# Limiting the number of indirect row gathers in flight on the GpSimd queue, in the attention phase and the edge-message phase

A Trainium2 kernel in raw Bass, reviewed for correctness before it was run.

## The reference

~~~python
import numpy as np
import jax
import jax.numpy as jnp
def _softmax(x, axis=-1):
    return jax.nn.softmax(x, axis=axis)
def _gelu(x):
    return jax.nn.gelu(x, approximate=True)
def _silu(x):
    return jax.nn.silu(x)
def _sigmoid(x):
    return jax.nn.sigmoid(x)
def _layernorm(x, axis=-1, eps=1e-05):
    m = jnp.mean(x, axis=axis, keepdims=True)
    v = jnp.var(x, axis=axis, keepdims=True)
    return (x - m) / jnp.sqrt(v + eps)
def _scatter_add(tgt, idx, src, axis=0):
    return tgt.at[idx].add(src)
def _segment_sum(src, seg, n):
    return jax.ops.segment_sum(src, seg, n)
kernel_name = 'mk_gnn_ffn_d2_gnn_r8_9b8248'
def setup_inputs(seed: int=0):
    np.random.seed(seed)
    _w = jnp.asarray
    def _rec_inputs():
        import jax
        import jax.numpy as jnp
        _gk = jax.random.key(seed)
        x = -0.0003713 + 1 * jax.random.normal(jax.random.fold_in(_gk, 1), (6250, 256), jnp.float32)
        src = jax.random.randint(jax.random.fold_in(_gk, 2), (100000,), 0, 6250, jnp.int32)
        dst = jnp.minimum((6250 * jax.random.uniform(jax.random.fold_in(_gk, 3), (100000,)) ** 2.0).astype(jnp.int32), 49999)
        _o = jnp.argsort(dst, stable=True)
        src = src[_o]
        dst = dst[_o]
        edge_attr_128 = -5.16925e-05 + 1.00005 * jax.random.normal(jax.random.fold_in(_gk, 11), (100000, 128), jnp.float32)
        return (x, src, dst, edge_attr_128)
    x, src, dst, edge_attr_128 = _rec_inputs()
    def _L0_gnn_setup():
        import jax, jax.numpy as jnp
        import numpy as np
        N_NODES = 6250
        N_EDGES = 200000
        H_SIZE = 256
        HEADS = 8
        HEAD_DIM = H_SIZE // HEADS
        NEG_SLOPE = 0.2
        key = jax.random.key(seed)
        k_x, k_e, k_w, k_as, k_ad, k_b = jax.random.split(key, 6)
        x = jax.random.normal(k_x, (N_NODES, H_SIZE), dtype=jnp.float32)
        edge_index = jax.random.randint(k_e, (2, N_EDGES), 0, N_NODES, dtype=jnp.int64)
        scale = 1.0 / np.sqrt(H_SIZE)
        W = jax.random.normal(k_w, (H_SIZE, HEADS, HEAD_DIM), dtype=jnp.float32) * scale
        att_src = jax.random.normal(k_as, (HEADS, HEAD_DIM), dtype=jnp.float32) * scale
        att_dst = jax.random.normal(k_ad, (HEADS, HEAD_DIM), dtype=jnp.float32) * scale
        bias = jnp.zeros((H_SIZE,), dtype=jnp.float32)
        return {'x': x, 'edge_index': edge_index, 'W': W, 'att_src': att_src, 'att_dst': att_dst, 'bias': bias}
    _L0_gnn_all = _L0_gnn_setup()
    _L0_gnn_in = {k: v for k, v in _L0_gnn_all.items() if k in ('W', 'att_src', 'att_dst', 'bias')}
    del _L0_gnn_all
    def _L0_ffn_setup():
        import jax, jax.numpy as jnp
        import numpy as np
        E = 8
        K = 2
        D = 256
        H = 512
        DOUT = 256
        EPS = 1e-05
        key = jax.random.key(seed)
        ks = jax.random.split(key, 9)
        s = 0.02
        return {'x': jax.random.normal(ks[0], (4, 1024, D), jnp.float32), 'gamma': 1.0 + 0.05 * jax.random.normal(ks[1], (D,), jnp.float32), 'beta': 0.05 * jax.random.normal(ks[2], (D,), jnp.float32), 'Wr': 0.01 * jax.random.normal(ks[3], (D, E), jnp.float32), 'br': jnp.zeros((E,), jnp.float32), 'W1': s * jax.random.normal(ks[4], (E, D, H), jnp.float32), 'b1': s * jax.random.normal(ks[5], (E, H), jnp.float32), 'W2': s * jax.random.normal(ks[6], (E, H, DOUT), jnp.float32), 'b2': s * jax.random.normal(ks[7], (E, DOUT), jnp.float32)}
    _L0_ffn_all = _L0_ffn_setup()
    _L0_ffn_in = {k: v for k, v in _L0_ffn_all.items() if k in ('gamma', 'beta', 'Wr', 'br', 'W1', 'b1', 'W2', 'b2')}
    del _L0_ffn_all
    def _L1_gnn_setup():
        import jax, jax.numpy as jnp
        import numpy as np
        N_NODES = 6250
        N_EDGES = 100000
        IN_DIM = 256
        OUT_DIM = 256
        EDGE_DIM = 128
        BN_EPS = 1e-05
        key = jax.random.key(seed)
        ks = jax.random.split(key, 10)
        s = lambda d: 1.0 / np.sqrt(d)
        return {'x': jax.random.normal(ks[0], (N_NODES, IN_DIM), dtype=jnp.float32), 'edge_index': jax.random.randint(ks[1], (2, N_EDGES), 0, N_NODES, dtype=jnp.int64), 'edge_attr': jax.random.normal(ks[2], (N_EDGES, EDGE_DIM), dtype=jnp.float32), 'W_edge': jax.random.uniform(ks[3], (EDGE_DIM, IN_DIM), jnp.float32, -s(EDGE_DIM), s(EDGE_DIM)), 'b_edge': jnp.zeros((IN_DIM,), jnp.float32), 'W1': jax.random.uniform(ks[4], (IN_DIM, OUT_DIM), jnp.float32, -s(IN_DIM), s(IN_DIM)), 'b1': jnp.zeros((OUT_DIM,), jnp.float32), 'W2': jax.random.uniform(ks[5], (OUT_DIM, OUT_DIM), jnp.float32, -s(OUT_DIM), s(OUT_DIM)), 'b2': jnp.zeros((OUT_DIM,), jnp.float32), 'eps': jnp.float32(0.0), 'gamma': jnp.ones((OUT_DIM,), jnp.float32), 'beta': jnp.zeros((OUT_DIM,), jnp.float32)}
    _L1_gnn_all = _L1_gnn_setup()
    _L1_gnn_in = {k: v for k, v in _L1_gnn_all.items() if k in ('W_edge', 'b_edge', 'W1', 'b1', 'W2', 'b2', 'eps', 'gamma', 'beta')}
    del _L1_gnn_all
    def _L1_ffn_setup():
        import jax, jax.numpy as jnp
        import numpy as np
        E, D, H, TOP_K = (6, 256, 256, 2)
        ROUTER_H = D // 2
        key = jax.random.key(seed)
        ks = jax.random.split(key, 12)
        s = 1.0 / np.sqrt(D)
        sh = 1.0 / np.sqrt(H)
        sr = 1.0 / np.sqrt(ROUTER_H)
        return {'features': jax.random.normal(ks[0], (8, 512, D), dtype=jnp.float32), 'router_w1': jax.random.uniform(ks[1], (D, ROUTER_H), jnp.float32, -s, s), 'router_b1': jnp.zeros((ROUTER_H,), jnp.float32), 'router_w2': jax.random.uniform(ks[2], (ROUTER_H, E), jnp.float32, -sr, sr), 'router_b2': jnp.zeros((E,), jnp.float32), 'expert_w1': jax.random.uniform(ks[3], (E, D, H), jnp.float32, -s, s), 'expert_b1': jnp.zeros((E, H), jnp.float32), 'expert_w2': jax.random.uniform(ks[4], (E, H, H), jnp.float32, -sh, sh), 'expert_b2': jnp.zeros((E, H), jnp.float32), 'expert_w3': jax.random.uniform(ks[5], (E, H, D), jnp.float32, -sh, sh), 'expert_b3': jnp.zeros((E, D), jnp.float32)}
    _L1_ffn_all = _L1_ffn_setup()
    _L1_ffn_in = {k: v for k, v in _L1_ffn_all.items() if k in ('router_w1', 'router_b1', 'router_w2', 'router_b2', 'expert_w1', 'expert_b1', 'expert_w2', 'expert_b2', 'expert_w3', 'expert_b3')}
    del _L1_ffn_all
    return {'x': x, 'src': src, 'dst': dst, 'edge_attr_128': edge_attr_128, 'L0_gnn_W': _L0_gnn_in['W'], 'L0_gnn_att_src': _L0_gnn_in['att_src'], 'L0_gnn_att_dst': _L0_gnn_in['att_dst'], 'L0_gnn_bias': _L0_gnn_in['bias'], 'L0_ffn_gamma': _L0_ffn_in['gamma'], 'L0_ffn_beta': _L0_ffn_in['beta'], 'L0_ffn_Wr': _L0_ffn_in['Wr'], 'L0_ffn_br': _L0_ffn_in['br'], 'L0_ffn_W1': _L0_ffn_in['W1'], 'L0_ffn_b1': _L0_ffn_in['b1'], 'L0_ffn_W2': _L0_ffn_in['W2'], 'L0_ffn_b2': _L0_ffn_in['b2'], 'L1_gnn_W_edge': _L1_gnn_in['W_edge'], 'L1_gnn_b_edge': _L1_gnn_in['b_edge'], 'L1_gnn_W1': _L1_gnn_in['W1'], 'L1_gnn_b1': _L1_gnn_in['b1'], 'L1_gnn_W2': _L1_gnn_in['W2'], 'L1_gnn_b2': _L1_gnn_in['b2'], 'L1_gnn_eps': _L1_gnn_in['eps'], 'L1_gnn_gamma': _L1_gnn_in['gamma'], 'L1_gnn_beta': _L1_gnn_in['beta'], 'L1_ffn_router_w1': _L1_ffn_in['router_w1'], 'L1_ffn_router_b1': _L1_ffn_in['router_b1'], 'L1_ffn_router_w2': _L1_ffn_in['router_w2'], 'L1_ffn_router_b2': _L1_ffn_in['router_b2'], 'L1_ffn_expert_w1': _L1_ffn_in['expert_w1'], 'L1_ffn_expert_b1': _L1_ffn_in['expert_b1'], 'L1_ffn_expert_w2': _L1_ffn_in['expert_w2'], 'L1_ffn_expert_b2': _L1_ffn_in['expert_b2'], 'L1_ffn_expert_w3': _L1_ffn_in['expert_w3'], 'L1_ffn_expert_b3': _L1_ffn_in['expert_b3']}
def reference(x, src, dst, edge_attr_128, L0_gnn_W, L0_gnn_att_src, L0_gnn_att_dst, L0_gnn_bias, L0_ffn_gamma, L0_ffn_beta, L0_ffn_Wr, L0_ffn_br, L0_ffn_W1, L0_ffn_b1, L0_ffn_W2, L0_ffn_b2, L1_gnn_W_edge, L1_gnn_b_edge, L1_gnn_W1, L1_gnn_b1, L1_gnn_W2, L1_gnn_b2, L1_gnn_eps, L1_gnn_gamma, L1_gnn_beta, L1_ffn_router_w1, L1_ffn_router_b1, L1_ffn_router_w2, L1_ffn_router_b2, L1_ffn_expert_w1, L1_ffn_expert_b1, L1_ffn_expert_w2, L1_ffn_expert_b2, L1_ffn_expert_w3, L1_ffn_expert_b3):
    import jax
    import jax.numpy as jnp
    def _L0_gnn_ref(x, edge_index, W, att_src, att_dst, bias):
        import jax, jax.numpy as jnp
        import numpy as np
        N_NODES = 6250
        N_EDGES = 200000
        H_SIZE = 256
        HEADS = 8
        HEAD_DIM = H_SIZE // HEADS
        NEG_SLOPE = 0.2
        N = x.shape[0]
        h = jnp.einsum('nf,fhd->nhd', x, W)
        a_src = jnp.sum(h * att_src, axis=-1)
        a_dst = jnp.sum(h * att_dst, axis=-1)
        src = edge_index[0]
        dst = edge_index[1]
        e = jax.nn.leaky_relu(a_src[src] + a_dst[dst], NEG_SLOPE)
        e_max = jax.ops.segment_max(e, dst, num_segments=N)
        e_exp = jnp.exp(e - e_max[dst])
        denom = jax.ops.segment_sum(e_exp, dst, num_segments=N)
        alpha = e_exp / (denom[dst] + 1e-16)
        msg = h[src] * alpha[:, :, None]
        out = jax.ops.segment_sum(msg, dst, num_segments=N)
        out = out.reshape(N, -1) + bias
        return jax.nn.relu(out)
    def _L0_ffn_ref(x, gamma, beta, Wr, br, W1, b1, W2, b2):
        import jax, jax.numpy as jnp
        import numpy as np
        E = 8
        K = 2
        D = 256
        H = 512
        DOUT = 256
        EPS = 1e-05
        mu = jnp.mean(x, axis=-1, keepdims=True)
        var = jnp.mean(jnp.square(x - mu), axis=-1, keepdims=True)
        xn = (x - mu) * jax.lax.rsqrt(var + EPS) * gamma + beta
        logits = jnp.einsum('bsd,de->bse', xn, Wr) + br
        top_vals, top_idx = jax.lax.top_k(logits, K)
        w = jax.nn.softmax(top_vals, axis=-1)
        w_full = jnp.einsum('bsk,bske->bse', w, jax.nn.one_hot(top_idx, E, dtype=w.dtype))
        y = jnp.zeros(x.shape[:-1] + (DOUT,), x.dtype)
        for e in range(E):
            h = jax.nn.gelu(jnp.einsum('bsd,dh->bsh', xn, W1[e]) + b1[e], approximate=False)
            y_e = jnp.einsum('bsh,hd->bsd', h, W2[e]) + b2[e]
            y = y + y_e * w_full[..., e, None]
        return y
    def _L1_gnn_ref(x, edge_index, edge_attr, W_edge, b_edge, W1, b1, W2, b2, eps, gamma, beta):
        import jax, jax.numpy as jnp
        import numpy as np
        N_NODES = 6250
        N_EDGES = 100000
        IN_DIM = 256
        OUT_DIM = 256
        EDGE_DIM = 128
        BN_EPS = 1e-05
        src, dst = (edge_index[0], edge_index[1])
        e = edge_attr @ W_edge + b_edge
        msg = jax.nn.relu(x[src] + e)
        agg = jax.ops.segment_sum(msg, dst, num_segments=x.shape[0])
        h = (1.0 + eps) * x + agg
        h = jax.nn.relu(h @ W1 + b1) @ W2 + b2
        mean = jnp.mean(h, axis=0)
        var = jnp.var(h, axis=0)
        h = (h - mean) * jax.lax.rsqrt(var + BN_EPS) * gamma + beta
        return jax.nn.relu(h)
    def _L1_ffn_ref(features, router_w1, router_b1, router_w2, router_b2, expert_w1, expert_b1, expert_w2, expert_b2, expert_w3, expert_b3):
        import jax, jax.numpy as jnp
        import numpy as np
        E, D, H, TOP_K = (6, 256, 256, 2)
        ROUTER_H = D // 2
        rh = jax.nn.relu(features @ router_w1 + router_b1)
        expert_logits = jax.nn.softmax(rh @ router_w2 + router_b2, axis=-1)
        top_w, top_i = jax.lax.top_k(expert_logits, TOP_K)
        routing_weights = jax.nn.softmax(top_w, axis=-1)
        h1 = jax.nn.relu(jnp.einsum('bsd,edh->bseh', features, expert_w1) + expert_b1)
        h2 = jax.nn.relu(jnp.einsum('bseh,ehf->bsef', h1, expert_w2) + expert_b2)
        expert_out = jnp.einsum('bsef,efo->bseo', h2, expert_w3) + expert_b3
        sel = jnp.take_along_axis(expert_out, top_i[:, :, :, None], axis=2)
        combined = jnp.sum(sel * routing_weights[..., None], axis=2)
        return combined
    edge_index = jnp.stack([src, dst])
    x = x + _L0_gnn_ref(_layernorm(x, axis=-1), edge_index, L0_gnn_W, L0_gnn_att_src, L0_gnn_att_dst, L0_gnn_bias)
    x = x + _L0_ffn_ref(_layernorm(x, axis=-1)[None], L0_ffn_gamma, L0_ffn_beta, L0_ffn_Wr, L0_ffn_br, L0_ffn_W1, L0_ffn_b1, L0_ffn_W2, L0_ffn_b2)[0]
    x = x + _L1_gnn_ref(_layernorm(x, axis=-1), edge_index, edge_attr_128, L1_gnn_W_edge, L1_gnn_b_edge, L1_gnn_W1, L1_gnn_b1, L1_gnn_W2, L1_gnn_b2, L1_gnn_eps, L1_gnn_gamma, L1_gnn_beta)
    x = x + _L1_ffn_ref(_layernorm(x, axis=-1)[None], L1_ffn_router_w1, L1_ffn_router_b1, L1_ffn_router_w2, L1_ffn_router_b2, L1_ffn_expert_w1, L1_ffn_expert_b1, L1_ffn_expert_w2, L1_ffn_expert_b2, L1_ffn_expert_w3, L1_ffn_expert_b3)[0]
    return x
_drawn_inputs = setup_inputs
def setup_inputs(seed=0):
    import zlib
    import numpy as np
    out = dict(_drawn_inputs(seed))
    spreads = {'L0_gnn_bias': (0.0, 0.1),
     'L0_ffn_br': (0.0, 0.1),
     'L1_gnn_b_edge': (0.0, 0.1),
     'L1_gnn_b1': (0.0, 0.691),
     'L1_gnn_b2': (0.0, 0.8),
     'L1_gnn_gamma': (1.0, 0.2),
     'L1_gnn_beta': (0.0, 0.1),
     'L1_ffn_router_b1': (0.0, 0.1),
     'L1_ffn_router_b2': (0.0, 0.1),
     'L1_ffn_expert_b1': (0.0, 0.8),
     'L1_ffn_expert_b2': (0.0, 0.377),
     'L1_ffn_expert_b3': (0.0, 0.1)}
    factors = {'L0_gnn_att_dst': 2.929,
     'L0_ffn_gamma': 5.658,
     'L0_ffn_beta': 4.869,
     'L0_ffn_b1': 8.0,
     'L0_ffn_b2': 3.366}
    for name, (base, spread) in spreads.items():
        noise = np.random.default_rng([zlib.crc32(name.encode()), seed]).standard_normal(out[name].shape)
        drawn = base * np.exp(spread * noise) if base else spread * noise
        out[name] = jnp.asarray(drawn.astype(out[name].dtype))
    for name, factor in factors.items():
        out[name] = (out[name] * factor).astype(out[name].dtype)
    return out
~~~

## The kernel before

This version passed the check below.

Parts that the change does not touch are left out, as marked.

~~~python
import concourse.bass as bass
from concourse import mybir
from contextlib import ExitStack
fp32 = mybir.dt.float32
bf16 = mybir.dt.bfloat16
i32 = mybir.dt.int32
i16 = mybir.dt.int16
u32 = mybir.dt.uint32
ALU = mybir.AluOpType
ACT = mybir.ActivationFunctionType
AX = mybir.AxisListType
P = 128
N = 6250
D = 256
KD = D // P
E = 100000
HEADS = 8
HD = D // HEADS
NEG_SLOPE = 0.2
ED = 128
EPS = 1e-5
BIG = 1e30
NT = -(-N // P)
FULL_T = N // P
TAIL = N - FULL_T * P
CB = 8
EB = CB * P
NB = -(-E // EB)
NCH = NB * CB
LAST_E = E - (NB - 1) * EB
CQ = -(-NCH // P)
LAST_ROWS = NCH - (CQ - 1) * P
COUNT_AT, FURTHER_AT = 6, 12
BODIES_FIELD = 255
FIELD, FURTHER_FIELD = 63, (1 << 14) - 1
HC = CB // 2
BQ = P // CB
GT = 4
NG = NT // GT
GN = GT * P
ET = 2
EN = ET * P
PARTS = 3
EN_BITS = EN.bit_length() - 1
RT = 7
NR = NT // RT
XW = D + 2
REGION = NT * P + GN
HW = HD + 1
MSG = HEADS * HW
SC = 2 * CB
NS = NCH // SC
SLOTS = 4
PT = PARTS * 2 * HEADS
VW = P + HEADS
AHEAD = 10
class Mem:
    pass
def new_semaphore(nc, mem, ctx, name):
    s = ctx.enter_context(nc.semaphore(name))
    mem.used.append(s)
    return s
def gather_semaphore(nc, mem, name):
    return mem.top.enter_context(nc.semaphore(name))
# ... lines 65 to 91 left out
def phase_front(nc, mem, a):
    WN = MSG + HEADS
    XB, HB_ = 2, 2
    with ExitStack() as ctx:
        sb = lambda n, s, d=fp32: ctx.enter_context(nc.sbuf_tensor(f"fr_{n}", s, d))
        pb = lambda n, s: ctx.enter_context(nc.psum_tensor(f"fr_{n}", s, fp32))
        sem = lambda n: new_semaphore(nc, mem, ctx, f"fr_{n}")
# ... lines 99 to 119 left out
        W = sb("W", [P, KD, WN])
# ... lines 121 to 145 left out
        HALVES = ((0, GT), (GT, RT - GT))
# ... lines 147 to 149 left out
        QUADS = [(of, q, min(4, CQ - q)) for of in range(2) for q in range(0, CQ, 4)]
        @block.gpsimd
        def _(pool):
# ... lines 153 to 166 left out
            pool.wait_ge(made, 7)
            pool.memset(mem.perm[:, :, 0:P].rearrange("p w (h c) -> p w h c", c=SC)[:, :, :, 0], 0.0).then_inc(made, 1)
            pool.iota(mem.iota_row[:, :], pattern=[[1, P]], base=0, channel_multiplier=0,
                      allow_small_or_imprecise_dtypes=True).then_inc(made, 1)
# ... lines 171 to 220 left out
        def _(dve):
# ... lines 222 to 310 left out
            for w, op in ((0, ALU.min), (1, ALU.max)):
                ins = v.tensor_reduce(mm[:, w, :], ps_m[0:CQ, w, :].rearrange("q (b c) -> q b c", c=CB), AX.X, op)
            ins.then_inc(ev, 1)
            dve.wait_ge(ev, 1)
# ... lines 315 to 325 left out
            for h in range(2):
                at = slice(h * HEADS // 2, (h + 1) * HEADS // 2)
                v.tensor_copy(chain_rows[:, 0, at, 1:SC], any_end[:, 0, 0:SC - 1].unsqueeze(1)
                              .to_broadcast([NS, HEADS // 2, SC - 1])).then_inc(ends_step, 1)
                v.tensor_copy(chain_rows[:, 1, at, 1:SC], any_end[:, 1, SC - 1:0:-1].unsqueeze(1)
                              .to_broadcast([NS, HEADS // 2, SC - 1])).then_inc(ends_step, 1)
            v.tensor_copy(flags[:, 0:1], any_end[:, 0, SC - 1:SC]).then_inc(ends_step, 1)
            v.tensor_copy(flags[:, 1:2], any_end[:, 1, 0:1]).then_inc(ends_step, 1)
            take(3)
# ... lines 335 to 416 left out
        def _(act):
# ... lines 418 to 448 left out
            def take(n, h, u, t0, nt):
                s = n % HB_
                if h == 0 and n >= HB_:
                    act.wait_ge(h_stored[s], 16 * (n // HB_))
                    act.wait_ge(a_taken, n - HB_ + 1)
                if h == 0 and n + 1 < NR:
                    scaled_room(n + 1)
                for j in range(nt):
# ... lines 457 to 459 left out
                    if n + 1 < NR:
                        scaled(n + 1, t0 + j)
                    if h == 1 and j == 0 and n + 1 < NR:
                        turned(*halves[u + 1])
            root(0)
# ... lines 465 to 469 left out
            for n, h, u, t0, nt in halves:
                if h == 0 and u + 1 < len(halves):
                    turned(*halves[u + 1])
                if h == 1 and n + 2 < NR:
                    root(n + 2)
                take(n, h, u, t0, nt)
# ... lines 476 to 484 left out
def bodies(eng, do):
# ... lines 486 to 489 left out
    do(NB - 1, 1, NB // 2 - 1)
def cols(tensor, at, n):
    return tensor[:, at:at + n] if isinstance(at, int) else tensor[:, bass.ds(at, n)]
def chunks(tensor, at, n):
    return tensor[:, at:at + n, :] if isinstance(at, int) else tensor[:, bass.ds(at, n), :]
def last_plus(n, b):
    return not isinstance(b, int) or b + n < NB
def gather_rows(pool, mem, msg, landed, k, j):
    c, s = k * SC + j, k % SLOTS
    pool.indirect_dma_start(msg[:, s, j, :], None, mem.h_table[:, :],
                            bass.IndirectOffsetOnAxis(ap=mem.src_idx[:, c:c + 1].bitcast(u32), axis=0)).then_inc(landed[s], 16)
def phase_node_scores(nc, mem, msg, landed):
    with ExitStack() as ctx:
        sb = lambda n, s, d=fp32: ctx.enter_context(nc.sbuf_tensor(f"ns_{n}", s, d))
        sem = lambda n: new_semaphore(nc, mem, ctx, f"ns_{n}")
# ... lines 505 to 515 left out
        ps = ctx.enter_context(nc.psum_tensor("ns_ps", [P, 2 * 512], fp32))
        ps_e = ctx.enter_context(nc.psum_tensor("ns_pse", [P, 512], fp32))
        ps_n = ctx.enter_context(nc.psum_tensor("ns_psn", [P, 512], fp32))
# ... lines 519 to 523 left out
        STEPS = 5
# ... lines 525 to 531 left out
        def _(pool):
            for j in range(AHEAD):
                gather_rows(pool, mem, msg, landed, 0, j)
        @block.scalar
        def _(act):
# ... lines 537 to 541 left out
        def _(dve):
            nc.vector.memset(best_src[:, :, :], -BIG).then_inc(start, 1)
            dve.wait_ge(start, 1)
            def body(b):
                first, count, before = pairs_loop(dve, mem, b)
                for j in range(CB):
                    c = b * CB + j
                    nc.vector.tensor_copy(ends[:, 0, :], cols(mem.src_idx, c, 1).to_broadcast([P, P])).then_inc(ends_ready, 1)
                    nc.vector.tensor_copy(ends[:, 1, :], cols(mem.dst_e, c, 1).to_broadcast([P, P])).then_inc(ends_ready, 1)
# ... lines 551 to 565 left out
                    with dve.Fori(0, count) as r:
                        q, t = before * CB + count * j + r, tile_of(first, r)
                        dve.wait_ge(taken, c + 1)
                        nc.vector.tensor_scalar(inside[:, :], end_rows[:, 1, :], col(mem.node_id, t), None,
# ... lines 570 to 592 left out
                if k < PARTS - 1:
                    nc.vector.tensor_tensor(rest[:, k, :, :], left, part, ALU.subtract).then_inc(split, 1)
                    dve.wait_ge(split, 2 * k + 5)
                    left = rest[:, k, :, :]
        @block.tensor
        def _(pe):
            def body(b):
                for j in range(CB):
                    c = b * CB + j
                    pe.wait_ge(ends_ready, 2 * c + 2)
                    for r in range(2):
                        ins = nc.tensor.matmul(ps_e[:, r * P:(r + 1) * P], ends[:, r, :], mem.ident[:, :], start=True, stop=True)
                    ins.then_inc(ends_turned, 1)
                    with pe.Fori(0, NT) as t:
                        pe.wait_ge(inside_ready, c * NT + t + 1)
                        nc.tensor.matmul(ps_n[:, 0:HEADS], inside[:, :], tile_at(mem.a_node, t)[:, 0:HEADS],
                                         start=True, stop=True).then_inc(found, 1)
                    pe.wait_ge(spread_ready, c + 1)
                    for h in range(HEADS):
                        ins = nc.tensor.matmul(ps[:, h * P:(h + 1) * P], spread[:, h, :], mem.ident[:, :], start=True, stop=True)
                    ins.then_inc(turned, 1)
            general(pe, body)
def phase_attention(nc, mem, acc, msg, landed):
    LEAD = 3
    with ExitStack() as ctx:
        sb = lambda n, s, d=fp32: ctx.enter_context(nc.sbuf_tensor(f"at_{n}", s, d))
        sem = lambda n: new_semaphore(nc, mem, ctx, f"at_{n}")
        member = [sb(f"member{k}", [P, CB, P]) for k in range(3)]
        first_t = sb("first_t", [P, 2, EB], bf16)
        more_t = sb("more_t", [P, EB], bf16)
        dst_row = sb("dst_row", [P, 2, EB], i16)
        zeros = sb("zeros", [P, P], bf16)
        resets = sb("resets", [P, 2, 2, P])
        chain_reset = sb("chain_reset", [1, 2, 2 * P])
        of_dst = sb("of_dst", [P, 2, SC, 2 * HEADS])
        score, shift, above = sb("score", [P, HEADS, SC]), sb("shift", [P, HEADS, SC]), sb("above", [P, HEADS, SC])
        run_f, run_b, run_to, run_max = (sb(n, [P, P]) for n in ("run_f", "run_b", "run_to", "run_max"))
        carry_row, carry_col = sb("carry_row", [1, 2, HEADS, SC]), sb("carry_col", [P, 2])
        bound = sb("bound", [1, 2, HEADS])
        early, fall, scale, scale_1 = (sb(n, [1, HEADS]) for n in ("early", "fall", "scale", "scale_1"))
        ps_a = ctx.enter_context(nc.psum_tensor("at_ps", [P, 3, 512], fp32))
        ps_s = ctx.enter_context(nc.psum_tensor("at_pss", [P, 2, 512], fp32))
        ps_t = ctx.enter_context(nc.psum_tensor("at_pst", [P, 512], fp32))
        ps_c = ctx.enter_context(nc.psum_tensor("at_psc", [P, 512], fp32))
        ps_r = ctx.enter_context(nc.psum_tensor("at_psr", [P, 512], fp32))
        made, taken = sem("made"), sem("taken")
        first_marked, first_spread = sem("first_marked"), sem("first_spread")
        more_marked, more_spread = sem("more_marked"), sem("more_spread")
        scored, turned, scanned, crossed = sem("scored"), sem("turned"), sem("scanned"), sem("crossed")
# ... lines 642 to 651 left out
        CHAINED = 6
# ... lines 653 to 661 left out
        def steps(eng, do):
            rounds = (NS - LEAD - 1) // SLOTS
            with eng.Fori(0, rounds) as i:
                for s in range(SLOTS):
                    do(SLOTS * i + s, s, i)
            for k in range(rounds * SLOTS, NS):
                do(k, k % SLOTS, k // SLOTS)
        def later(n, k, s, i):
            return k + n, (s + n) % SLOTS, i + (s + n) // SLOTS
        def has(n, k):
            return not isinstance(k, int) or k + n < NS
        def use_of(s, i):
            return 2 * i + s // 2 + 1
        @block.sync
        def _(sp):
            for k in range(NS):
                if k == 1:
                    sp.wait_ge(taken, 1)
                elif k >= 2:
                    sp.wait_ge(scored, 2 * k - 2)
                for b in (2 * k, 2 * k + 1):
                    sp.dma_start(dst_row[:, b % 2, :], mem.dst_flat[b * EB:(b + 1) * EB].partition_broadcast(P)).then_inc(dst_in[b % 2], 16)
                if k >= 2:
                    sp.wait_ge(scanned, 4 * k - 4)
                for w in range(2):
                    at = k * SC * P + w
                    for h in range(HEADS):
                        sp.dma_start(resets[h * SC:(h + 1) * SC, k % 2, w, :],
                                     mem.reset_flat[at:at + SC * P].rearrange("(c e) -> c e", e=P)).then_inc(reset_in[k % 2], 16)
                sp.dma_start(chain_reset[:, k % 2, :], mem.chain_flat[k, :].unsqueeze(0)).then_inc(chain_in[k % 2], 16)
        @block.gpsimd
        def _(pool):
            for k in range(NS):
                if k >= SLOTS:
                    pool.wait_ge(slot_read, k - SLOTS + 1)
                for j in range(AHEAD if k == 0 else 0, SC):
                    gather_rows(pool, mem, msg, landed, k, j)
        @block.vector
        def _(dve):
            dve.sem_inc(more_spread, 1)
            dve.sem_inc(first_read, 2)
            dve.sem_inc(more_read, 1)
            nc.vector.memset(zeros[:, :], 0.0).then_inc(made, 1)
            nc.vector.memset(bound[:, :, :], -BIG).then_inc(made, 1)
            dve.wait_ge(made, 2)
            def mark(dst, b, t):
                return nc.vector.scalar_tensor_tensor(dst[:, :, :], mem.iota_row[:, :].unsqueeze(1).to_broadcast([P, CB, P]),
                                                      col(mem.neg_base, t),
                                                      cols(mem.dst_e, b * CB, CB).unsqueeze(2).to_broadcast([P, CB, P]),
                                                      op0=ALU.subtract, op1=ALU.is_equal)
            def mark_t(k, p, first):
                dve.wait_ge(dst_in[p], 16 * k + 16)
                if not isinstance(k, int) or k > 0:
                    dve.wait_ge(first_spread, 2 * k + (p - 1))
                nc.vector.tensor_scalar(first_t[:, p, :], dst_row[:, p, :], col(mem.node_id, first), None,
                                        ALU.is_equal).then_inc(first_marked, 1)
            def mark_more_t(p, pair):
                first, count, further = pair
                with dve.If(count > 1):
                    with dve.Fori(1, count) as r:
                        dve.wait_ge(more_spread, further + r)
                        nc.vector.tensor_scalar(more_t[:, :], dst_row[:, p, :],
                                                col(mem.node_id, tile_of(first, r)), None, ALU.is_equal).then_inc(more_marked, 1)
            def take_spread(k, s):
                for p in range(2):
                    ins = nc.vector.tensor_reduce(of_dst[:, s % 2, p * CB:(p + 1) * CB, :],
                                                  ps_s[:, p, 0:CB * PT].rearrange("p (c k h) -> p c h k", c=CB, k=PARTS),
                                                  AX.X, ALU.add)
                ins.then_inc(taken, 1)
            def scores(k, s, i):
                dve.wait_ge(landed[s], 16 * SC * (i + 1))
                dve.wait_ge(taken, k + 1)
                if not isinstance(k, int) or k > 0:
# ... lines 735 to 756 left out
            def carry_over(k, s, i):
# ... lines 758 to 763 left out
                nc.vector.tensor_scalar(fall[:, :], fall[:, :], 0.0, flag(k, 2), ALU.min, ALU.mult).then_inc(chained, 1)
                nc.vector.scalar_tensor_tensor(bound[:, 0, :], carry_row[:, 0, :, SC - 1], flag(k, 0), edge_of[0],
                                               op0=ALU.add, op1=ALU.max).then_inc(chained, 1)
            def scan_edges(k, s, i):
# ... lines 768 to 773 left out
            def shift_scores(k, s, i):
                dve.wait_ge(turned_back, k + 1)
                nc.vector.tensor_tensor(above[:, :, :], turn_back.rearrange("p (h c) -> p h c", c=SC),
                                        heads_first(of_dst[:, s % 2, :, :], HEADS), ALU.max).then_inc(shifted, 1)
                dve.wait_ge(shifted, 2 * k + 1)
# ... lines 779 to 825 left out
            def body(k, s, i):
# ... lines 827 to 834 left out
                if has(2, k):
                    take_spread(k + 2, (s + 2) % SLOTS)
                mark_first(k, 1, pairs[1][0])
                weigh(k, s, 1)
# ... lines 839 to 861 left out
        def _(pe):
            pe.wait_ge(made, 2)
            def spread_scores(k, pairs, free=None):
# ... lines 865 to 868 left out
                for p in range(2):
                    pe.wait_ge(first_marked, 2 * k + (p + 1))
                    for j in range(CB):
                        ins = nc.tensor.matmul(ps_s[:, p, j * PT:(j + 1) * PT], first_t[:, p, j * P:(j + 1) * P],
                                               tile_at(mem.parts, pairs[p][0]), start=(j == 0), stop=True, skip_group_check=True)
                    ins.then_inc(first_spread, 1)
                for p in range(2):
                    first, count, further = pairs[p]
                    with pe.If(count > 1):
                        with pe.Fori(1, count) as r:
                            pe.wait_ge(more_marked, further + r)
                            for j in range(CB):
                                ins = nc.tensor.matmul(ps_s[:, p, j * PT:(j + 1) * PT], more_t[:, j * P:(j + 1) * P],
                                                       tile_at(mem.parts, tile_of(first, r)), start=False, stop=True,
# ... lines 883 to 887 left out
            def cross_chunks(k):
# ... lines 889 to 891 left out
                heads = ps_c[0:1, 0:2 * VW].rearrange("p (w v) -> p w v", v=VW)[:, :, 0:P]\
                    .rearrange("p w (h c) -> p w h c", c=SC)[:, :, :, 0]
                nc.tensor.matmul(heads, mem.ones[0:1, 0:1], bound[:, :, :], start=False, stop=True, skip_group_check=True)\
                    .then_inc(crossed, 1)
# ... lines 896 to 908 left out
            def products(which, k, s, p, half):
                for j in range(half * HC, (half + 1) * HC):
                    c = p * CB + j
                    ins = nc.tensor.matmul(ps_a[:, which, 0:MSG], member[which][:, j, :], msg[:, s, c, :], start=(j == 0), stop=False)
                return ins
# ... lines 914 to 967 left out
        def _(act):
# ... lines 969 to 991 left out
            def body(k, s, i):
# ... lines 993 to 997 left out
                if has(1, k):
                    weights(k + 1, (s + 1) % SLOTS)
                copy_first(k, 1, pairs[1][0])
                copy_further(k, pairs[0])
# ... lines 1002 to 1005 left out
def phase_route(nc, mem, a, m, src):
    NE, BUFS = m.experts, 3
    with ExitStack() as ctx:
        sb = lambda n, s, d=fp32: ctx.enter_context(nc.sbuf_tensor(f"{m.name}r_{n}", s, d))
        pb = lambda n, s: ctx.enter_context(nc.psum_tensor(f"{m.name}r_{n}", s, fp32))
        sem = lambda n: new_semaphore(nc, mem, ctx, f"{m.name}r_{n}")
# ... lines 1012 to 1017 left out
        part = lambda n: sb(n, [P, RT, NE])
        L, L2, same, cand, at, number, region = (part(n) for n in ("L", "L2", "same", "cand", "at", "number", "region"))
        hot = [part(f"hot{w}") for w in range(2)]
        low, total, pos_f = sb("low", [P, RT]), sb("total", [P, RT]), sb("pos_f", [P, RT])
# ... lines 1022 to 1053 left out
        sent = [gather_semaphore(nc, mem, f"{m.name}r_sent{s}") for s in range(BUFS)]
        block = ctx.enter_context(nc.Block(no_gpsimd_drain=True))
        HALVES = ((0, GT), (GT, RT - GT))
# ... lines 1057 to 1294 left out
        def _(pe):
# ... lines 1296 to 1332 left out
            def logits(n, h, u, t0, nt):
                if m.router_hidden:
                    pe.wait_ge(rh_ready, u + 1)
                else:
                    pe.wait_ge(xt_ready, u + 1)
                if h == 0 and n >= 2:
                    pe.wait_ge(l_read, n - 1)
                for j in range(nt):
# ... lines 1341 to 1360 left out
            for n in range(NR):
# ... lines 1362 to 1377 left out
                turn_y(n + 2)
                if m.router_hidden and n == 0:
                    count(n)
                if n + 1 < NR:
# ... lines 1382 to 1455 left out
def phase_experts(nc, mem, a, m):
    NE, LAYERS = m.experts, len(m.weights)
    HB, hiddens = m.HB, m.hiddens
    HPG = hiddens * HB
    with ExitStack() as ctx:
        sb = lambda n, s, d=fp32: ctx.enter_context(nc.sbuf_tensor(f"{m.name}e_{n}", s, d))
        pb = lambda n, s: ctx.enter_context(nc.psum_tensor(f"{m.name}e_{n}", s, fp32))
        sem = lambda n: new_semaphore(nc, mem, ctx, f"{m.name}e_{n}")
        W = m.W + [sb(f"w{l}", [P, NE, KD if l == 0 else HB, D if l == hiddens else m.hidden]) for l in range(m.early, LAYERS)]
        B = m.B
# ... lines 1466 to 1478 left out
        sent = gather_semaphore(nc, mem, m.name + "e_sent")
        hid_done, act_done, y_done, y_ready, y_free = sem("hid_done"), sem("act_done"), sem("y_done"), sem("y_ready"), sem("y_free")
        block = ctx.enter_context(nc.Block(no_gpsimd_drain=True))
        TOP = 2 * NT * P // EN + NE
# ... lines 1483 to 1493 left out
        def _(sp):
            sp.sem_inc(whose_in, 1)
            def weights(e):
                for l in range(m.early, LAYERS):
                    if 0 < e and e + 1 < NE:
                        sp.dma_start(W[l][:, e + 1, :, :], a[m.weights[l]][e + 1, :, :].rearrange("(k p) n -> p k n", p=P)
                                     ).then_inc(w_in[e + 1], 16)
            def load(e, r, g):
                sp.wait_ge(whose_in, g + 1)
                at = (r * EN + e * REGION).with_bounds(min_val=0, max_val=NE * REGION - EN)
                sp.dma_start(xs[:, :, :], mem.x_sorted[bass.ds(at, EN), :].rearrange("(p t) f -> p t f", t=ET)).then_inc(xs_in, 16)
            groups(sp, load, weights)
            total = sp.snap(number_of(sp, 0, NE - 1, 1) + number_of(sp, 1, NE - 1, 0))
# ... lines 1507 to 1535 left out
        def _(pe):
# ... lines 1537 to 1543 left out
            def group(e, r, g):
                for l in range(hiddens):
# ... lines 1546 to 1548 left out
                    for b in range(HB):
                        pe.wait_ge(act_done, g * HPG + (l * HB + b + 1))
                        for k in range(kb):
                            if l > 0 and b == 0:
                                pe.wait_ge(act_done, g * HPG + ((l - 1) * HB + k + 3))
                            ins = nc.tensor.matmul(ps_h[:, (l * HB + b) % 2, 0:EN], W[l][:, e, k, b * P:(b + 1) * P],
# ... lines 1555 to 1568 left out
        def _(act):
# ... lines 1570 to 1575 left out
            def turned(g):
                act.wait_ge(tr_done, g + 1)
                feature_major(nc, m, xT, ps_t, EN).then_inc(xt_ready, 1)
                act.wait_ge(dest_ready, g if isinstance(g, int) and g > 0 else (g if not isinstance(g, int) else 1))
                of = whose[:, g & 1, :, :] if isinstance(g, int) else \
                    whose[:, bass.ds(g & 1, 1), :, :].rearrange("p a t w -> p (a t) w")
# ... lines 1582 to 1592 left out
def phase_combine(nc, mem, m, out=None):
    TC, BUFS = 7, 3
    SIZES = (3, 7, 7, 7, 7, 7, 5, 4, 2)
    BLOCKS = [(sum(SIZES[:n]), nt) for n, nt in enumerate(SIZES)]
    STEPS = len(BLOCKS)
    with ExitStack() as ctx:
        sb = lambda n, s, d=fp32: ctx.enter_context(nc.sbuf_tensor(f"{m.name}c_{n}", s, d))
        sem = lambda n: new_semaphore(nc, mem, ctx, f"{m.name}c_{n}")
# ... lines 1601 to 1619 left out
        def load(eng, n):
            t0, nt = BLOCKS[n]
            s = n % BUFS
            if n >= BUFS:
                eng.wait_ge(taken, n - BUFS + 1)
            at = t0 * P * 2
            eng.dma_start(rows[:, s, 0:nt, :, :].rearrange("p t w f -> p t (w f)"),
                          mem.y_table[at:at + nt * P * 2, :].rearrange("(t p w) f -> p t (w f)", p=P, w=2)).then_inc(rows_in[s], 16)
        @block.scalar
        def _(act):
# ... lines 1630 to 1641 left out
def phase_combine_norm(nc, mem, m, xn, bias_ap, table):
    BUFS = 3
    SIZES = (2, 5, 7, 7, 7, 7, 7, 4, 3)
    BLOCKS = [(sum(SIZES[:n]), nt) for n, nt in enumerate(SIZES)]
    STEPS = len(BLOCKS)
    with ExitStack() as ctx:
        sb = lambda n, s: ctx.enter_context(nc.sbuf_tensor(f"cn_{n}", s, fp32))
        sem = lambda n: new_semaphore(nc, mem, ctx, f"cn_{n}")
# ... lines 1650 to 1661 left out
        def _(sp):
            def load(n):
                if n >= BUFS:
                    sp.wait_ge(taken, n - BUFS + 1)
                t0, nt = BLOCKS[n]
                at = t0 * P * 2
                sp.dma_start(rows[:, n % BUFS, 0:nt, :, :].rearrange("p t w f -> p t (w f)"),
                             mem.y_table[at:at + nt * P * 2, :].rearrange("(t p w) f -> p t (w f)", p=P, w=2)).then_inc(rows_in[n % BUFS], 16)
            def store(n):
                sp.wait_ge(biased, n + 1)
# ... lines 1672 to 1755 left out
def sparse_moe(nc, mem, a, m, src, out=None):
    with ExitStack() as ctx:
        sb = lambda n, s, d=fp32: ctx.enter_context(nc.sbuf_tensor(f"{m.name}_{n}", s, d))
        m.w12 = sb("w12", [P, NT, 2])
        m.plan = sb("plan", [1, 3, m.experts], i32)
        if m.affine:
            m.gb = sb("gb", [P, 2, KD])
        m.router_loads = 4
        m.HB, m.hiddens = m.hidden // P, len(m.weights) - 1
        m.B = [sb(f"b{l}", [P, m.experts, m.HB]) for l in range(m.hiddens)]
        m.W, m.room_at = [], 0
        for l in range(m.early):
            kb, width = KD if l == 0 else m.HB, D if l == m.hiddens else m.hidden
            size = m.experts * kb * width
            m.W.append(m.room[:, m.room_at:m.room_at + size].rearrange("p (e k n) -> p e k n", e=m.experts, k=kb))
            m.room_at += size
        m.b_last = m.room[:, m.room_at:m.room_at + m.experts * D].rearrange("p (e f) -> p e f", f=D)
        m.room_at += m.experts * D
        phase_route(nc, mem, a, m, src)
        phase_experts(nc, mem, a, m)
        if out is None:
            phase_combine_norm(nc, mem, m, mem.acc, a["L1_gnn_b_edge"], mem.xn_table)
        else:
            phase_combine(nc, mem, m, out)
def phase_edge_messages(nc, mem, a, acc):
    RING = 4
    with ExitStack() as ctx:
        sb = lambda n, s, d=fp32: ctx.enter_context(nc.sbuf_tensor(f"em_{n}", s, d))
        pb = lambda n, s: ctx.enter_context(nc.psum_tensor(f"em_{n}", s, fp32))
        sem = lambda n: new_semaphore(nc, mem, ctx, f"em_{n}")
        We = sb("We", [P, D])
        msg = sb("msg", [P, RING, CB, D])
        attr = sb("attr", [P, 2, CB, ED])
        attr_t = sb("attr_t", [P, 2, EB])
        member = [sb(f"member{k}", [P, CB, P]) for k in range(3)]
        ps_t = pb("pst", [P, 2, HC * P])
        ps_e = [pb(f"pse{s}", [P, HC, D]) for s in range(2)]
        ps_a = pb("psa", [P, 2, 512])
        cleared, w_in, part_in = sem("cleared"), sem("w_in"), sem("part_in")
        tr_done, at_ready, e_done = sem("tr_done"), sem("at_ready"), sem("e_done")
        add_done, relu_done = sem("add_done"), sem("relu_done")
        first_ready, more_ready = sem("first_ready"), sem("more_ready")
        summed, acc_done, slot_read = sem("summed"), sem("acc_done"), sem("slot_read")
        landed = [gather_semaphore(nc, mem, "em_landed" + str(s)) for s in range(RING)]
        attr_in = [sem(f"attr_in{s}") for s in range(2)]
        block = ctx.enter_context(nc.Block(no_gpsimd_drain=True))
        def batches(eng, do):
            rounds = (NB - 3) // RING
            with eng.Fori(0, rounds) as i:
                for s in range(RING):
                    do(RING * i + s, s, i)
            for b in range(rounds * RING, NB):
                do(b, b % RING, b // RING)
        def is_further(r):
            return (r + (P // 2 - 2)) >> 6
        @block.sync
        def _(sp):
            sp.dma_start(We[:, :], a["L1_gnn_W_edge"]).then_inc(w_in, 16)
            def load(b, s, i):
                sp.wait_ge(tr_done, 2 * b + 2)
                if isinstance(b, int) and b == NB - 1:
                    full = LAST_E // P
                    at = b * EB
                    sp.dma_start(attr[0:LAST_E % P, s, full, :], a["edge_attr_128"][at + full * P:E, :]).then_inc(part_in, 16)
                    sp.wait_ge(part_in, 16)
                    sp.dma_start(attr[:, s, 0:full, :], a["edge_attr_128"][at:at + full * P, :]
                                 .rearrange("(c p) f -> p c f", p=P)).then_inc(attr_in[s], 16)
                else:
                    rows = a["edge_attr_128"][b * EB:(b + 1) * EB, :] if isinstance(b, int) else \
                        a["edge_attr_128"][bass.ds(b * EB, EB), :]
                    sp.dma_start(attr[:, s, :, :], rows.rearrange("(c p) f -> p c f", p=P)).then_inc(attr_in[s], 16)
            bodies(sp, load)
        @block.gpsimd
        def _(pool):
            for b in range(NB):
                s = b % RING
                if b >= RING:
                    pool.wait_ge(slot_read, b - RING + 2)
                for j in range(CB):
                    c = b * CB + j
                    pool.indirect_dma_start(msg[:, s, j, :], None, mem.xn_table[:, :],
                                            bass.IndirectOffsetOnAxis(ap=mem.src_idx[:, c:c + 1].bitcast(u32), axis=0))\
                        .then_inc(landed[s], 16)
        @block.vector
        def _(dve):
            dve.sem_inc(acc_done, 1)
            nc.vector.memset(acc[:, :, 0:D], 0.0).then_inc(cleared, 1)
            dve.wait_ge(cleared, 1)
            def mark(dst, b, t):
                return nc.vector.scalar_tensor_tensor(dst[:, :, :], mem.iota_row[:, :].unsqueeze(1).to_broadcast([P, CB, P]),
                                                      col(mem.neg_base, t),
                                                      cols(mem.dst_e, b * CB, CB).unsqueeze(2).to_broadcast([P, CB, P]),
                                                      op0=ALU.subtract, op1=ALU.is_equal)
            def mark_first(b, s):
                first, _, _ = pairs_loop(dve, mem, b)
                mark(member[s % 2], b, first).then_inc(first_ready, 1)
            def add(b, s, i):
                dve.wait_ge(landed[s], 16 * CB * (i + 1))
                for h in range(2):
                    half = slice(h * HC, (h + 1) * HC)
                    dve.wait_ge(e_done, 2 * b + (h + 5))
                    nc.vector.tensor_tensor(msg[:, s, half, :], ps_e[h][:, :, :], msg[:, s, half, :], ALU.add)\
                        .then_inc(add_done, 1)
            def accumulate(q, t, bank):
                dve.wait_ge(acc_done, q + 1)
# ... lines 1861 to 1866 left out
            def body(b, s, i):
# ... lines 1868 to 1873 left out
                if last_plus(1, b):
                    add(b + 1, (s + 1) % RING, i + (s + 1) // RING)
                    mark_first(b + 1, s + 1)
                accumulate(before + (count - 1), tile_of(first, count - 1), is_further(count).with_bounds(min_val=0, max_val=1))
            batches(dve, body)
        @block.tensor
        def _(pe):
# ... lines 1881 to 1884 left out
            def turn(b, s, i, free=None):
                pe.wait_ge(attr_in[s % 2], 16 * (i + 1))
                for h in range(2):
                    pe.wait_ge(at_ready, 2 * b + (h + 1))
                    for j in range(HC):
                        ins = nc.tensor.transpose(ps_t[:, h, j * P:(j + 1) * P], attr[:, s % 2, h * HC + j, :], mem.ident[:, :])
                        if h == 0 and j == 0 and free is not None:
                            ins.then_inc(free, 1)
                    ins.then_inc(tr_done, 1)
# ... lines 1894 to 1901 left out
            def products(bank, marks, s, b):
                for j in range(CB):
                    if bank == 0 and j % HC == 0:
                        pe.wait_ge(relu_done, 2 * b + (j // HC + 1))
                    ins = nc.tensor.matmul(ps_a[:, bank, 0:D], marks[:, j, :], msg[:, s, j, :], start=(j == 0), stop=(j == CB - 1))
                return ins
            turn(0, 0, 0)
# ... lines 1909 to 1949 left out
def hidden_of(acc, g, k, j=0, nt=None):
    w = min(GN, (NT - g * GT) * P)
    at = g * GT * MSG + k * w
    return acc[:, :, :].rearrange("p t f -> p (t f)")[:, at + j * P:at + (w if nt is None else (j + nt) * P)]
def phase_node_hidden(nc, mem, a, acc, scale, shift):
    NQ = NG + 1
    with ExitStack() as ctx:
        sb = lambda n, s, d=fp32: ctx.enter_context(nc.sbuf_tensor(f"ml_{n}", s, d))
        pb = lambda n, s: ctx.enter_context(nc.psum_tensor(f"ml_{n}", s, fp32))
        sem = lambda n: new_semaphore(nc, mem, ctx, f"ml_{n}")
# ... lines 1960 to 2096 left out
def build(nc, a, out):
# ... lines 2098 to 2100 left out
    with top:
        sb = lambda n, s, d=fp32: top.enter_context(nc.sbuf_tensor(n, s, d))
        mem.x_sorted = nc.dram_tensor("x_sorted", [8 * REGION, XW], fp32, kind="Internal").ap()
        mem.y_table = nc.dram_tensor("y_table", [2 * NT * P + 2 * GN, D], fp32, kind="Internal").ap()
        mem.tick = top.enter_context(nc.semaphore("tick"))
        mem.used, mem.top = [], top
        dr = lambda n, s, d=fp32: nc.dram_tensor(n, s, d, kind="Internal").ap()
# ... lines 2108 to 2123 left out
        mem.mean, mem.rstd = sb("mean", [P, NT]), sb("rstd", [P, NT])
        mem.room = sb("room", [P, SLOTS * SC * MSG])
        mem.X = mem.room[:, 0:NT * D].rearrange("p (t f) -> p t f", f=D)
        mem.spare = mem.room[:, NT * D:]
        acc = mem.acc = sb("acc", [P, NT, MSG])
        with ExitStack() as inner:
            mem.parts = inner.enter_context(nc.sbuf_tensor("parts", [P, NT, PT], bf16))
            early = inner.enter_context(ExitStack())
            mem.a_node = early.enter_context(nc.sbuf_tensor("a_node", [P, NT, 2 * HEADS], fp32))
            phase_front(nc, mem, a)
            msg = mem.room[:, :].rearrange("p (s c f) -> p s c f", s=SLOTS, c=SC)
            landed = [gather_semaphore(nc, mem, "at_landed" + str(s)) for s in range(SLOTS)]
            phase_node_scores(nc, mem, msg, landed)
            early.close()
            phase_attention(nc, mem, acc, msg, landed)
        clear_semaphores(nc, mem)
        m = Moe()
# ... lines 2141 to 2164 left out
_OUTS = [((N, D), "float32")]
def kernel(**inputs):
# ... lines 2167 to 2172 left out
    for name, value in inputs.items():
# ... lines 2174 to 2177 left out
        args[name] = nc.dram_tensor(f"in_{name}_dram", a.shape, _mybir.dt.from_np(a.dtype), kind="ExternalInput").ap()
    outs = [nc.dram_tensor(f"out_{i}_dram", shape, _mybir.dt.from_np(_np.dtype(dtype)), kind="ExternalOutput").ap()
# ... lines 2180 to 2184 left out
~~~

## The change

The two phases that fetch node rows by edge source issue many indirect DMAs from the GpSimd queue, until now held back only by the reuse of the ring slots. The change caps the outstanding gathers with `IN_FLIGHT = 12`. Before every fourth gather the GpSimd engine waits until the gather twelve places earlier has landed, using the existing `landed` semaphores and the slot and position of that earlier gather. The data flow and the consumers' waits stay as they were.

~~~diff
--- before.py
+++ after.py
@@ -613,8 +613,9 @@
                     ins.then_inc(turned, 1)
             general(pe, body)
 def phase_attention(nc, mem, acc, msg, landed):
     LEAD = 3
+    IN_FLIGHT = 12
     with ExitStack() as ctx:
         sb = lambda n, s, d=fp32: ctx.enter_context(nc.sbuf_tensor(f"at_{n}", s, d))
         sem = lambda n: new_semaphore(nc, mem, ctx, f"at_{n}")
         member = [sb(f"member{k}", [P, CB, P]) for k in range(3)]
@@ -694,8 +695,11 @@
             for k in range(NS):
                 if k >= SLOTS:
                     pool.wait_ge(slot_read, k - SLOTS + 1)
                 for j in range(AHEAD if k == 0 else 0, SC):
+                    if j % 4 == 0 and k * SC + j >= IN_FLIGHT:
+                        old, at = divmod(k * SC + j - IN_FLIGHT, SC)
+                        pool.wait_ge(landed[old % SLOTS], 16 * (SC * (old // SLOTS) + at + 1))
                     gather_rows(pool, mem, msg, landed, k, j)
         @block.vector
         def _(dve):
             dve.sem_inc(more_spread, 1)
@@ -1778,8 +1782,9 @@
         else:
             phase_combine(nc, mem, m, out)
 def phase_edge_messages(nc, mem, a, acc):
     RING = 4
+    IN_FLIGHT = 12
     with ExitStack() as ctx:
         sb = lambda n, s, d=fp32: ctx.enter_context(nc.sbuf_tensor(f"em_{n}", s, d))
         pb = lambda n, s: ctx.enter_context(nc.psum_tensor(f"em_{n}", s, fp32))
         sem = lambda n: new_semaphore(nc, mem, ctx, f"em_{n}")
@@ -1832,8 +1837,11 @@
                 if b >= RING:
                     pool.wait_ge(slot_read, b - RING + 2)
                 for j in range(CB):
                     c = b * CB + j
+                    if j % 4 == 0 and c >= IN_FLIGHT:
+                        old, at = divmod(c - IN_FLIGHT, CB)
+                        pool.wait_ge(landed[old % RING], 16 * (CB * (old // RING) + at + 1))
                     pool.indirect_dma_start(msg[:, s, j, :], None, mem.xn_table[:, :],
                                             bass.IndirectOffsetOnAxis(ap=mem.src_idx[:, c:c + 1].bitcast(u32), axis=0))\
                         .then_inc(landed[s], 16)
         @block.vector
~~~

## The check

The check is the build for the chip, then a run in the instruction-level simulator with its race detector on. The run must end, and the outputs must be finite and agree with the reference within bounds. The ways it can end:

A. it passes
B. a data race: two accesses to the same memory (SBUF, PSUM or DRAM) that nothing orders, a PSUM bank conflict among them
C. a semaphore race: a wait that different increments can meet, or an increment or clear that is not ordered with a wait and can change what the wait sees
D. deadlock or hang: instructions wait on each other for ever, whether the build finds the cycle, the simulator stops, or the run times out
E. NaN or inf turns up in an output or on the way
F. wrong values: finite, but they differ from the reference by more than the check allows
G. a read of memory that was never written or still holds another tile's data, or an access out of bounds
H. the build refuses the kernel: no space, an operand or instruction that the hardware rules do not allow, or a check of the builder such as low-precision accumulation
I. the chip stops the program with an error

## The review, before the run

**What the change touches.** Only the GpSimd streams of `phase_attention` and `phase_edge_messages` change. No tile, bank, operand or shape changes. The new instructions are waits on `landed[...]`, which the gathers themselves increment by 16.

**Index arithmetic, attention.** With g = 16k + j, `divmod(k * SC + j - IN_FLIGHT, SC)` gives these targets:
- For j = 0, 4, 8 the target is group k-1 at positions 4, 8, 12.
- For j = 12 the target is group k at position 0.

The thresholds are 16·(16·(old // 4) + 5, 9, 13 or 1). Group `old` is use `old // SLOTS` of its slot, so the base count is right.

The first wait is k = 0, j = 12, on `landed[0]` at 16. The ten gathers issued in `phase_node_scores` increment the same semaphore, and they are counted. `gather_semaphore` does not append to `mem.used`, and `clear_semaphores` comes after the attention phase.

**Index arithmetic, edge messages.** With c = 8b + j, j = 0 gives group b-2 at position 4. j = 4 gives group b-1 at position 0. The thresholds are 16·(8·(old // 4) + 5 or 1). The first wait is b = 1, j = 4, on `landed[0]` at 16.

**Deadlock.** Every wait asks for a count that gathers earlier in the same GpSimd program already supply. At attention g = 12, gathers 0 to 11 have been issued and one increment is needed. A gather needs nothing more from GpSimd once issued. `slot_read` waits are unchanged and stand before the new ones, so no cycle appears.

**Buffer reuse.** `msg` slots are still guarded by `pool.wait_ge(slot_read, k - SLOTS + 1)` and `pool.wait_ge(slot_read, b - RING + 2)`. Consumers still wait for the complete count: `dve.wait_ge(landed[s], 16 * SC * (i + 1))` and `dve.wait_ge(landed[s], 16 * CB * (i + 1))`. No compute instruction reads rows on the strength of a partial count, so wrong values, stale reads and NaN are unlikely.

**Limits.** The largest threshold stays below the full counts already used, at most 16·16·13 = 3328 in attention and 16·8·25 = 3200 in edge messages. The added waits are Python-unrolled constants.

**The doubtful place: what the partial count means.** Before the change, every visible wait on `landed` asked for the total of a whole group, and no later group could increment that slot before `slot_read`. Exactly one set of increments could meet each wait.

The new waits ask for a count in the middle of a group. At attention k = 0, j = 12, twelve gathers have been issued on `landed[0]` with nothing between them, and the wait asks for 16. Any of the twelve can supply it, though the code means gather 0.

At k = 1, j = 0 all sixteen gathers of group 0 have been issued and the wait asks for 80. Any five can meet it. Edge messages repeat this: at b = 1, j = 4 eight gathers share `landed[0]` and the wait asks for 16.

The only possible excuse is that gathers on one queue complete in issue order. The Trainium skill, in "DMA: Bandwidth & Descriptors", denies it: DMAs through the same queue are not ordered in completion. It also says that two in flight on one semaphore can fill each other's count, and advises one semaphore per in-flight slot.

That the wait is only a throttle does not change its form. A detector sees a wait that different unordered increments can satisfy. It cannot know that no data depends on it.

The existing code appears to avoid this pattern. It has `dst_in` and `attr_in` per buffer and a separate `part_in` for the split last load. `pe.wait_ge(made, 2)` puts PE's work after DVE's opening `sem_inc`.

The place that deserves least trust is `pool.wait_ge(landed[old % SLOTS], ...)` in the attention phase, with its twin in edge messages. The change passes if the detector treats one GpSimd DMA queue as completing in order, or ignores surplus increments.

Chances: A 0.27, B 0.03, C 0.62, D 0.03, E 0.005, F 0.01, G 0.01, H 0.02, I 0.005.

Forecast: C

## The result

The version failed with a semaphore race.

~~~text
SemaphoreRace: Pool (I-3244) waits for semaphore $140 at_landed0 >= 16, which can be met by Pool (I-950) (incremented it to 16) and also by Pool (I-3241) (incremented it to 192): on hardware the wait may pass after either.
~~~

## The repair

A later version passed the same check. Against the failing version:

~~~diff
--- before.py
+++ after.py
@@ -608,19 +608,18 @@
                         nc.tensor.matmul(ps_n[:, 0:HEADS], inside[:, :], tile_at(mem.a_node, t)[:, 0:HEADS],
                                          start=True, stop=True).then_inc(found, 1)
                     pe.wait_ge(spread_ready, c + 1)
                     for h in range(HEADS):
                         ins = nc.tensor.matmul(ps[:, h * P:(h + 1) * P], spread[:, h, :], mem.ident[:, :], start=True, stop=True)
                     ins.then_inc(turned, 1)
             general(pe, body)
 def phase_attention(nc, mem, acc, msg, landed):
     LEAD = 3
-    IN_FLIGHT = 12
     with ExitStack() as ctx:
         sb = lambda n, s, d=fp32: ctx.enter_context(nc.sbuf_tensor(f"at_{n}", s, d))
         sem = lambda n: new_semaphore(nc, mem, ctx, f"at_{n}")
         member = [sb(f"member{k}", [P, CB, P]) for k in range(3)]
         first_t = sb("first_t", [P, 2, EB], bf16)
         more_t = sb("more_t", [P, EB], bf16)
         dst_row = sb("dst_row", [P, 2, EB], i16)
         zeros = sb("zeros", [P, P], bf16)
         resets = sb("resets", [P, 2, 2, P])
@@ -690,21 +689,20 @@
                         sp.dma_start(resets[h * SC:(h + 1) * SC, k % 2, w, :],
                                      mem.reset_flat[at:at + SC * P].rearrange("(c e) -> c e", e=P)).then_inc(reset_in[k % 2], 16)
                 sp.dma_start(chain_reset[:, k % 2, :], mem.chain_flat[k, :].unsqueeze(0)).then_inc(chain_in[k % 2], 16)
         @block.gpsimd
         def _(pool):
             for k in range(NS):
                 if k >= SLOTS:
                     pool.wait_ge(slot_read, k - SLOTS + 1)
                 for j in range(AHEAD if k == 0 else 0, SC):
-                    if j % 4 == 0 and k * SC + j >= IN_FLIGHT:
-                        old, at = divmod(k * SC + j - IN_FLIGHT, SC)
-                        pool.wait_ge(landed[old % SLOTS], 16 * (SC * (old // SLOTS) + at + 1))
+                    if j == CB and k > 0:
+                        pool.wait_ge(landed[(k - 1) % SLOTS], 16 * SC * ((k - 1) // SLOTS + 1))
                     gather_rows(pool, mem, msg, landed, k, j)
         @block.vector
         def _(dve):
             dve.sem_inc(more_spread, 1)
             dve.sem_inc(first_read, 2)
             dve.sem_inc(more_read, 1)
             nc.vector.memset(zeros[:, :], 0.0).then_inc(made, 1)
             nc.vector.memset(bound[:, :, :], -BIG).then_inc(made, 1)
             dve.wait_ge(made, 2)
@@ -1777,19 +1775,18 @@
         m.room_at += m.experts * D
         phase_route(nc, mem, a, m, src)
         phase_experts(nc, mem, a, m)
         if out is None:
             phase_combine_norm(nc, mem, m, mem.acc, a["L1_gnn_b_edge"], mem.xn_table)
         else:
             phase_combine(nc, mem, m, out)
 def phase_edge_messages(nc, mem, a, acc):
     RING = 4
-    IN_FLIGHT = 12
     with ExitStack() as ctx:
         sb = lambda n, s, d=fp32: ctx.enter_context(nc.sbuf_tensor(f"em_{n}", s, d))
         pb = lambda n, s: ctx.enter_context(nc.psum_tensor(f"em_{n}", s, fp32))
         sem = lambda n: new_semaphore(nc, mem, ctx, f"em_{n}")
         We = sb("We", [P, D])
         msg = sb("msg", [P, RING, CB, D])
         attr = sb("attr", [P, 2, CB, ED])
         attr_t = sb("attr_t", [P, 2, EB])
         member = [sb(f"member{k}", [P, CB, P]) for k in range(3)]
@@ -1830,23 +1827,22 @@
                         a["edge_attr_128"][bass.ds(b * EB, EB), :]
                     sp.dma_start(attr[:, s, :, :], rows.rearrange("(c p) f -> p c f", p=P)).then_inc(attr_in[s], 16)
             bodies(sp, load)
         @block.gpsimd
         def _(pool):
             for b in range(NB):
                 s = b % RING
                 if b >= RING:
                     pool.wait_ge(slot_read, b - RING + 2)
+                if b >= 2:
+                    pool.wait_ge(landed[(b - 2) % RING], 16 * CB * ((b - 2) // RING + 1))
                 for j in range(CB):
                     c = b * CB + j
-                    if j % 4 == 0 and c >= IN_FLIGHT:
-                        old, at = divmod(c - IN_FLIGHT, CB)
-                        pool.wait_ge(landed[old % RING], 16 * (CB * (old // RING) + at + 1))
                     pool.indirect_dma_start(msg[:, s, j, :], None, mem.xn_table[:, :],
                                             bass.IndirectOffsetOnAxis(ap=mem.src_idx[:, c:c + 1].bitcast(u32), axis=0))\
                         .then_inc(landed[s], 16)
         @block.vector
         def _(dve):
             dve.sem_inc(acc_done, 1)
             nc.vector.memset(acc[:, :, 0:D], 0.0).then_inc(cleared, 1)
             dve.wait_ge(cleared, 1)
             def mark(dst, b, t):
~~~

## Which parts matter

Each of these was run through the same check:

- only the part of the repair at lines 699 to 701 (from `if j % 4 == 0 and k * SC + j >= IN_FLIGHT:`) of the failing version: failed with a semaphore race ("SemaphoreRace: Pool (I-15606) waits for semaphore $117 em_landed0 >= 16, which can be met by Pool (I-15570) (incremented it to 16) and also by Pool (I-15591) (incremented it to 128): on hardware the wait may pass after either.")
- only the part of the repair at lines 1839 to 1843 (from `for j in range(CB):`) of the failing version: failed with a semaphore race, as before
- the repair without its part at lines 617 to 617 (from `IN_FLIGHT = 12`) of the failing version: passed the check
- the repair without its part at lines 1786 to 1786 (from `IN_FLIGHT = 12`) of the failing version: passed the check

## Why

The fault is a wait on part of a group's count. In `phase_attention` the lines are `old, at = divmod(k * SC + j - IN_FLIGHT, SC)` and `pool.wait_ge(landed[old % SLOTS], 16 * (SC * (old // SLOTS) + at + 1))`. The twin lines in `phase_edge_messages` use `CB` and `RING`.

The threshold `16 * (... + at + 1)` is meant to say that the gather at position `at` of group `old` has landed. The semaphore cannot say that. All sixteen gathers of an attention group, or all eight of an edge group, increment the same `landed[s]` by 16, and nothing orders their completions. A middle count therefore does not name a gather.

**The first message.** At k = 0 the loop starts at j = 10, because `AHEAD` is 10 and those ten gathers were issued in `phase_node_scores`. It issues j = 10 and j = 11. At j = 12 the test `j % 4 == 0 and k * SC + j >= IN_FLIGHT` holds, `divmod(0, 16)` gives group 0, position 0, and Pool waits for `landed[0]` at 16.

Twelve gathers have been issued on that semaphore by then, and 12 × 16 = 192. The tool names the increment to 16 (I-950) and the increment to 192 (I-3241). The wait, I-3244, comes right after that twelfth gather. Either increment could be the one that meets it.

**The second message.** With only the attention part repaired, the check stopped at `em_landed0 >= 16`, met by increments to 16 and to 128. 128 is 8 × 16, all of group 0. The wait is at b = 1, j = 4, where c = 12 gives group 0, position 0. The instruction numbers agree. The first and eighth gathers of group 0 lie 21 apart, three per gather, and the wait lies 15 after the eighth, which leaves room for the four gathers of group 1.

**What repairs it.** Two parts are needed.
- Attention: `if j == CB and k > 0:` with `pool.wait_ge(landed[(k - 1) % SLOTS], 16 * SC * ((k - 1) // SLOTS + 1))`.
- Edge messages: `if b >= 2:` with `pool.wait_ge(landed[(b - 2) % RING], 16 * CB * ((b - 2) // RING + 1))`.

Each asks for the full total of every gather issued so far on that slot. The next gather on that slot comes later in Pool's own program: group k + 3 in attention, group b + 2 in edge messages. The total is reached only when every gather has landed, whatever their order.

Either part alone still failed with a semaphore race, so both are necessary. This is a cure and not a silencing: the wait now states something the semaphore can prove. The Trainium skill, "DMA: Bandwidth & Descriptors", says that only the complete count shows that data has landed.

The price is a looser cap. The failing version meant to let about 15 gathers be outstanding. The repair allows up to 24 in attention (group k and half of group k + 1) and up to 16 in edge messages.

Removing the two `IN_FLIGHT = 12` lines has nothing to do with the fault: the repair passed with the first line left in, and passed again with the second left in.

**Not settled.** No run shows whether the checker would also object to the later middle counts, such as 80 at k = 1, j = 0, because each failing run named only one race. No run shows what either form of the cap does to speed.

## On a chip

On a chip the first wait would pass once any sixteen of the engines' single increments had arrived, possibly with no single gather complete, so the throttle could be looser than written. Wrong data is not expected, because the consumers shown still wait for whole-group counts such as `dve.wait_ge(landed[s], 16 * SC * (i + 1))` and slot reuse still waits on `slot_read`. This rests on the code shown and on the DMA page of the Trainium skill, which says that intermediate counts do not identify what landed; no chip run is shown.

## The review in hindsight

The review forecast C, and the result is C. The step that decided it was counting what had been issued before the first wait: "twelve gathers have been issued on `landed[0]` with nothing between them, and the wait asks for 16". The tool's 16 and 192 are that count. Its second location, b = 1, j = 4 with eight gathers on `landed[0]`, matches the 16 and 128 of the partly repaired run.

It also set aside the tempting excuse, that the wait is only a throttle on which no data depends, by noting that a detector judges the form of the wait.

One statement is too mild. "Any five can meet it" at k = 1, j = 0 treats each gather's 16 as arriving in one piece. The DMA page it relied on says the increments arrive one per engine, so 80 could be reached with no five gathers complete. This does not change the verdict.

## What to carry to other kernels

When a throttle or early wait is added on a semaphore that several DMAs in flight share, count the increments already issued on it at that wait. If the total issued exceeds the threshold and nothing orders the completions of those DMAs, different increments can meet it and the check may report a race, even if no data depends on the wait. Check whether the wait asks for the full total of everything issued on that semaphore so far, and whether anything further can be issued on it before the wait passes; the DMA page advises one semaphore per in-flight slot. When the same pattern is written in two phases, repair both: each failing run here named only one race, and the second place showed up only after the first was repaired.
